# A change to a kernel

A Trainium2 kernel in raw Bass. Each change is traced through the code before it is run; then its result is given, and at the end why.

## The inputs

The reference program's inputs, by name, type and shape:

~~~text
L0_attn_x: float32 [8, 512, 128]
L0_attn_wq: float32 [128, 128]
L0_attn_wk: float32 [128, 128]
L0_attn_wv: float32 [128, 128]
L0_attn_wo: float32 [128, 128]
L0_attn_w1: float32 [128, 352]
L0_attn_w2: float32 [352, 128]
L0_attn_w3: float32 [128, 352]
L0_attn_ln1_g: float32 [128]
L0_attn_ln1_b: float32 [128]
L0_attn_ln2_g: float32 [128]
L0_attn_ln2_b: float32 [128]
L0_ffn_theta: float32 [128, 128]
L0_ffn_phi: float32 [128, 128]
L0_ffn_theta_noise: float32 [128, 128]
L0_ffn_phi_noise: float32 [128, 128]
~~~

## The kernel

This version passes the check below. Parts that the changes do not touch are left out, as marked.

~~~python
import math
import concourse.bass as bass
import concourse.mybir as mybir
import numpy as np
from contextlib import ExitStack
FP32 = mybir.dt.float32
BF16 = mybir.dt.bfloat16
ALU = mybir.AluOpType
ACT = mybir.ActivationFunctionType
AX = mybir.AxisListType.X
BATCH, SEQ, DIM = 8, 512, 128
HEADS = 16
HD = DIM // HEADS
HIDDEN = 352
P = 128
TILES = SEQ // P
PAIRS = HEADS // 2
QUADS = HEADS // 4
CHUNKS = [(0, 128), (128, 128), (256, 96)]
# ... lines 20 to 26 left out
SPLIT_ROWS = 16 * len(SLOTS_Q)
SHIFT_ROWS = SPLIT_ROWS + 1
K_DMAS, Q_DMAS = 16 * 3, 16 * 12
A_USES = 7
# ... lines 31 to 34 left out
def build(nc, x, cos_t, sin_t, wq, wk, wv, wo, w1, w2, w3, g1, b1, g2, b2,
          theta, phi, theta_n, phi_n, out):
    ctx = ExitStack()
    with ctx:
        def sb(name, shape, dt=FP32):
            return ctx.enter_context(nc.sbuf_tensor(name, shape, dt))
        def sem(name):
            return ctx.enter_context(nc.semaphore(name))
# ... lines 43 to 46 left out
        cos_sb = sb("cos_sb", [P, SEQ])
        sin_sb = sb("sin_sb", [P, SEQ])
        wqk = sb("wqk", [P, 4, P])
        wv_sb = sb("wv_sb", [P, P])
        wo_sb = sb("wo_sb", [P, P])
        w1_sb = sb("w1_sb", [P, HIDDEN])
        w3_sb = sb("w3_sb", [P, HIDDEN])
        w2_sb = sb("w2_sb", [P, 3, P])
        gb = sb("gb", [P, 4])
        raw = sb("raw", [P, 4, P])
        ang = sb("ang", [P, 2, P])
        turns = sb("turns", [P, 2, P])
# ... lines 59 to 75 left out
        n1T = sb("n1T", [P, SEQ])
        rot = sb("rot", [P, 2, 2, SEQ])
# ... lines 78 to 80 left out
        vaug = sb("vaug", [P, 2, TILES, HEADS, 32])
        qz = sb("qz", [P, 2, PAIRS, 2, SEQ], BF16)
        ks = sb("ks", [P, 2, PAIRS, SEQ], BF16)
# ... lines 84 to 98 left out
        n2T = sb("n2T", [P, SEQ])
        up = sb("up", [P, 3, SEQ])
        sg = sb("sg", [P, 5, SEQ])
        act_up = sb("act_up", [P, 3, SEQ])
        gated = sb("gated", [P, 3, SEQ])
        x2 = sb("x2", [P, TILES, P])
        n3 = sb("n3", [P, TILES, P])
        n3T = sb("n3T", [P, SEQ])
        t_sq = sb("t_sq", [P, TILES, 2 * P])
        t_z = sb("t_z", [P, TILES, P])
        x3 = sb("x3", [P, TILES, P])
        s_ps = ctx.enter_context(nc.psum_tensor("s_ps", [P, 3, 512], FP32))
        a_ps = ctx.enter_context(nc.psum_tensor("a_ps", [P, 2, 512], FP32))
# ... lines 112 to 120 stand in the diff
        spec_ready = sem("spec_ready")
        rot_ready = sem("rot_ready")
        x_in = sem("x_in")
        x_stats = sem("x_stats")
        x_mv = sem("x_mv")
        x_negm = sem("x_negm")
        x_lnvar = sem("x_lnvar")
        x_rstd = sem("x_rstd")
# ... lines 129 to 131 left out
        front_mm = sem("front_mm")
        front_dve = sem("front_dve")
# ... lines 134 to 174 left out
        tail_mm = sem("tail_mm")
        tail_dve = sem("tail_dve")
# ... lines 177 to 187 left out
        silu_u = sem("silu_u")
# ... lines 189 to 192 left out
        x2_rstd = sem("x2_rstd")
        n3_ready = sem("n3_ready")
        z2_ready = sem("z2_ready")
        lnz2 = sem("lnz2")
        mag2 = sem("mag2")
        x3_ready = sem("x3_ready")
        stored = sem("stored")
# ... lines 200 to 207 stand in the diff
            eng.sem_inc(waits_passed, 1)
        def batches(eng, first, body, tail):
            def peeled(b):
                body(b, b % 2, b + 2 <= last, b + 1 <= last, b >= 1, b >= 2)
            first()
            peeled(0)
            peeled(1)
            with eng.Fori(1, BATCH // 2 - 1) as pair:
                body(2 * pair, 0, True, True, True, True)
                body(2 * pair + 1, 1, True, True, True, True)
            peeled(last - 1)
            peeled(last)
# ... lines 220 to 234 stand in the diff
                    wait_alone(sp, x1_ready, f - 1)
                if not (isinstance(f, int) and f < 1):
                    wait_alone(sp, x_in, 16 * f)
                sp.dma_start(xt[:, p, :, :], x[f].rearrange("(t p) d -> p t d", p=P)).then_inc(x_in, 16)
            def stack(f, p):
                if not (isinstance(f, int) and f < 1):
                    wait_alone(sp, q_stacked, Q_DMAS * f)
                    wait_alone(sp, k_stacked, K_DMAS * f)
                def spill_q(part, s, n):
                    sp.wait_ge(s, n)
                    sp.dma_start(q_dram[part], parts[:, 0, part, :]).then_inc(q_spilled, 16)
                def spill_k(part, s, n):
                    sp.wait_ge(s, n)
                    sp.dma_start(k_dram[:, part], parts[:, 1, part, :]).then_inc(k_spilled, 16)
                def stack_q(part):
                    wait_alone(sp, q_spilled, 48 * f + 16 * (part + 1))
                    if part == 0 and not (isinstance(f, int) and f < 2):
                        sp.wait_ge(pv_done, 16 * (f - 1))
                    src = q_dram[part].rearrange("(s g d) n -> g d s n", g=2, d=HD)
                    for j in range(len(SLOTS_Q)):
                        for g in range(2) if SLOTS_Q[j] == part else ():
                            sp.dma_start(qz[16 * j + 8 * g:16 * j + 8 * g + 8, p, :, g, :], src[g]).then_inc(q_stacked, 16)
# ... lines 257 to 265 left out
                sp.wait_ge(k_spilled, 48 * (f + 1))
                for row, n in ((0, 3), (48, 2), (80, 1)):
                    sp.dma_start(ks[row:row + 16 * n, p, :, :],
                                 k_dram[:, 0:n].rearrange("s a r n -> (a r) s n")).then_inc(k_stacked, 16)
            def store(w):
                wait_alone(sp, x3_ready, w + 1)
                sp.dma_start(out[w].rearrange("(t p) d -> p t d", p=P), x3[:, :, :]).then_inc(stored, 16)
            def step(f, p):
                if not (isinstance(f, int) and f == last):
                    load_x(f + 1, 1 - p)
                stack(f, p)
# ... lines 277 to 282 stand in the diff
                step(2 * pair + 1, 1)
                step(2 * pair + 2, 0)
            step(last, 1)
            for w in range(BATCH - 3, BATCH):
                store(w)
            sp.wait_ge(stored, 16 * BATCH + 16)
        @block.gpsimd
        def _(pool):
# ... lines 291 to 298 stand in the diff
            nc.gpsimd.affine_select(out=causal_mask[:], in_=causal_mask[:], compare_op=ALU.is_ge, fill=NEG, base=0,
                                    pattern=[[0, 4], [-1, P]], channel_multiplier=1).then_inc(masks_made, 1)
            nc.gpsimd.affine_select(out=band_mask[:], in_=band_mask[:], compare_op=ALU.is_ge, fill=NEG, base=0,
                                    pattern=[[0, 2], [1, 2 * P]], channel_multiplier=-1).then_inc(consts_made, 1)
# ... lines 303 to 308 stand in the diff
                                                  ALU.add, ALU.mult)
                ins.then_inc(done, 1)
            def f_n0(f, p):
                pool.wait_ge(x_rstd, f + 1)
                wait_alone(pool, x_negm, f + 1)
                norm(n0, xt[:, p], f_negm[:, 0], f_rs[:, 0], n0_ready)
            def f_yn(f):
# ... lines 316 to 318 left out
            def f_y(f, p):
                norm(y[:, p], x1, f_negm[:, 1], f_rs[:, 1], y_ready)
                pool.wait_ge(y_ready, f + 1)
                nc.gpsimd.tensor_tensor(xy[:, p, :, :], x1[:, :, :], y[:, p, :, :], ALU.add).then_inc(xy_ready, 1)
            def f_rope(f, i):
                pool.wait_ge(front_dve, 6 * f + 3 + 2 * i)
                nc.gpsimd.tensor_tensor(roped[:, i, :], rot[:, i, 0, :], rot[:, i, 1, :], ALU.add).then_inc(roped_ready, 1)
            def f_resid_q(f):
                pool.wait_ge(high_ready, 2 * f + 1)
                nc.gpsimd.tensor_tensor(resid[:, 0, :], roped[:, 0, :], parts[:, 0, 0, :], ALU.subtract).then_inc(resid_q, 1)
            def f_low_q(f):
                pool.wait_ge(mid_ready, 2 * f + 1)
                pool.wait_ge(resid_q, f + 1)
                nc.gpsimd.tensor_tensor(parts[:, 0, 2, :], resid[:, 0, :], parts[:, 0, 1, :], ALU.subtract).then_inc(low_q, 1)
            def mask(b, s):
# ... lines 334 to 336 left out
                ins = nc.gpsimd.affine_select(out=own, in_=own, compare_op=ALU.is_ge, fill=0.0, base=0,
                                              pattern=[[0, 4], [1, P]], channel_multiplier=-1)
                if kt < 3:
                    nxt = prob[:, s % 4, :, :, P:2 * P].rearrange("p a g n -> p (a g) n")
                    ins = nc.gpsimd.affine_select(out=nxt, in_=nxt, compare_op=ALU.is_ge, fill=0.0, base=0,
                                                  pattern=[[0, 4], [-1, P]], channel_multiplier=1)
                ins.then_inc(masked, 1)
# ... lines 344 to 347 left out
            def t_u(w, c):
                pool.wait_ge(silu_s, 3 * w + c + 1)
                r = CHUNKS[c][1]
                nc.gpsimd.tensor_tensor(act_up[0:r, c, :], up[0:r, c, :], sg[0:r, 2 + c, :], ALU.mult).then_inc(silu_u, 1)
            def t_n3(w):
                pool.wait_ge(x2_rstd, w + 1)
                wait_alone(pool, x2_negm, w + 1)
# ... lines 355 to 360 stand in the diff
                f_resid_q(0)
                f_rope(0, 1)
                f_low_q(0)
                f_n0(1, 1)
            def body(b, p, has_early, has_front, has_tail, has_late):
                f, w = b + 1, b - 1
                for h in range(UNITS):
# ... lines 368 to 392 left out
            def tail():
                t_n3(last - 1)
                t_n2(last)
                for c in range(3):
                    t_u(last, c)
                t_n3(last)
            batches(pool, first, body, tail)
        @block.scalar
        def _(act):
            act.wait_ge(angles, 6)
            nc.scalar.activation(spec_w[:, 0:P], ang[:, 0, :], ACT.Sin).then_inc(spec_ready, 1)
            nc.scalar.activation(spec_w[:, P:2 * P], ang[:, 1, :], ACT.Sin).then_inc(spec_ready, 1)
            act.preload_act_table_set("natural_log_exp_and_others")
            def rsqrt(dst, tmp, var, lnsem, done, n):
                nc.scalar.activation(tmp, var, ACT.Ln, bias=eps_ap[:, 0:1]).then_inc(lnsem, 1)
                act.wait_ge(lnsem, n)
                nc.scalar.activation(dst, tmp, ACT.Exp, scale=-0.5).then_inc(done, 1)
            def magnitude(dst, tmp, z, lnsem, done, n):
                nc.scalar.activation(tmp, z, ACT.Ln, bias=eps_ap[:, 1:2]).then_inc(lnsem, 1)
                act.wait_ge(lnsem, n)
                nc.scalar.activation(dst, tmp, ACT.Exp, scale=0.5, bias=eps_ap[:, 2:3]).then_inc(done, 1)
# ... lines 414 to 416 left out
            def f_n0T(f):
                act.wait_ge(early_mm, 3 * f + 1)
                nc.scalar.activation(n0T[:, :], f_ps[:, :], ACT.Copy).then_inc(early_act, 1)
            def f_square(f, half):
                act.wait_ge(early_mm, 3 * f + 2 + half)
                nc.scalar.activation(f_sq[:, 2 * half:2 * half + 2, :].rearrange("p t n -> p (t n)"), f_ps[:, :],
# ... lines 423 to 426 left out
            def f_rs1(f):
                act.wait_ge(x1_mv, f + 1)
                rsqrt(f_rs[:, 1, :], f_ln[:, 1, :], f_mv[:, 1, :, 1], x1_lnvar, x1_rstd, f + 1)
            def f_rs2(f):
                act.wait_ge(vy_ready, f + 1)
                rsqrt(f_rs[:, 2, :], f_ln[:, 2, :], f_vyt[:, 1, :], vy_ln, vy_rstd, f + 1)
# ... lines 433 to 440 left out
            def maxT(a, c):
# ... lines 442 to 444 left out
                nc.scalar.activation(mxT[:, c % 2, :], a_ps[0:16, 1, 0:P], ACT.Copy, scale=-1.0).then_inc(maxT_out, 1)
            def shift(a, p, c):
                act.wait_ge(maxT_out, 4 * a + c + 1)
                dst = qz[SPLIT_ROWS:SHIFT_ROWS, p, 2 * c:2 * c + 2, :, :].rearrange("o s g n -> o (s g n)")
                act.dma_start(dst, mxT[:, c % 2, :]).then_inc(shift_in, 16)
            def exp(b, v):
# ... lines 451 to 455 left out
                bank = s_ps[:, v % 3, 0:2 * n].rearrange("p (g n) -> p g n", g=2)
                nc.scalar.activation(prob[:, (v // 2) % 4, v % 2, :, 0:n], bank, ACT.Exp, scale=SCALE).then_inc(exp_done, 1)
# ... lines 458 to 463 left out
            def t_sig(w, c):
                r = CHUNKS[c][1]
                act.wait_ge(tail_dve, 10 * w + 4 + c)
                nc.scalar.activation(sg[0:r, 0, :], up[0:r, c, :], ACT.Exp, scale=-1.0).then_inc(silu_e, 1)
# ... lines 468 to 474 left out
            def t_n3T(w):
                act.wait_ge(late_mm, 3 * w + 1)
                nc.scalar.activation(n3T[:, :], t_ps[:, :], ACT.Copy).then_inc(late_act, 1)
            def t_square(w, half):
                act.wait_ge(late_mm, 3 * w + 2 + half)
                nc.scalar.activation(t_sq[:, 2 * half:2 * half + 2, :].rearrange("p t n -> p (t n)"), t_ps[:, :],
                                     ACT.Square).then_inc(late_act, 1)
            def t_mag2(w):
                act.wait_ge(z2_ready, w + 1)
                magnitude(t_z[:, :, :], t_z[:, :, :], t_z[:, :, :], lnz2, mag2, w + 1)
            def first():
                for f in range(2):
                    f_rs0(f)
                    f_n0T(f)
# ... lines 489 to 503 stand in the diff
                    exp(b, h)
                    if h == 2 and has_tail:
                        o_copy(w, 3)
                    if h in (10, 18, 26):
                        o_copy(b, h // 8 - 1)
                    if h < 24 and h % 8 == MAXT_AT:
                        maxT(b, h // 8 + 1)
# ... lines 511 to 538 left out
                    if has_early:
# ... lines 540 to 547 left out
                        if h == 30:
                            f_rs1(b + 2)
                        if h == 31:
                            f_rs2(b + 2)
            def tail():
                o_copy(last, 3)
                t_n3T(last - 1)
                t_square(last - 1, 0)
                t_square(last - 1, 1)
                t_rs0(last)
                t_mag2(last - 1)
                for c in range(3):
                    t_sig(last, c)
                t_rs1(last)
                t_n3T(last)
                t_square(last, 0)
                t_square(last, 1)
                t_mag2(last)
# ... lines 566 to 599 stand in the diff
                ins.then_inc(s_st, 1)
                wait_alone(dve, s_st, n)
                for t in range(TILES):
                    ins = nc.vector.bn_aggr(mv[:, t, :], st[:, t, :])
                ins.then_inc(s_mv, 1)
                dve.wait_ge(s_mv, n)
                nc.vector.tensor_scalar(negm, mv[:, :, 0], -1.0, None, ALU.mult).then_inc(s_neg, 1)
            def f_stats0(f, p):
                dve.wait_ge(x_in, 16 * (f + 1))
                stats(xt[:, p], f_st[:, 0], f_mv[:, 0], f_negm[:, 0, :], x_stats, x_mv, x_negm, f + 1)
            def f_z1(f):
                dve.wait_ge(early_act, 3 * f + 3)
                nc.vector.tensor_tensor(f_z[:, :, :], f_sq[:, :, 0:P], f_sq[:, :, P:2 * P], ALU.add).then_inc(z1_ready, 1)
            def f_x1(f, p):
# ... lines 614 to 616 left out
                nc.vector.tensor_tensor(x1[:, :, :], xt[:, p, :, :], f_z[:, :, :], ALU.add).then_inc(x1_ready, 1)
                dve.wait_ge(x1_ready, f + 1)
                stats(x1, f_st[:, 1], f_mv[:, 1], f_negm[:, 1, :], x1_stats, x1_mv, x1_negm, f + 1)
            def f_vy(f):
                dve.wait_ge(x1_rstd, f + 1)
                nc.vector.tensor_tensor(f_vyt[:, 0, :], f_mv[:, 1, :, 1], f_rs[:, 1, :], ALU.mult).then_inc(vy_part, 1)
                dve.wait_ge(vy_part, f + 1)
                nc.vector.tensor_tensor(f_vyt[:, 1, :], f_vyt[:, 0, :], f_rs[:, 1, :], ALU.mult).then_inc(vy_ready, 1)
            def f_rs2(f):
                dve.wait_ge(vy_rstd, f + 1)
                nc.vector.tensor_tensor(f_rs[:, 3, :], f_rs[:, 1, :], f_rs[:, 2, :], ALU.mult).then_inc(rs2_ready, 1)
# ... lines 628 to 636 stand in the diff
                    dve.wait_ge(pv_done, 16 * (f - 1))
                nc.vector.tensor_copy(vaug[:, p, :, :, 0:HD].rearrange("p t h d -> p (t h) d"),
                                      f_ps[:, :].rearrange("p (a d) -> p a d", d=HD)).then_inc(front_dve, 1)
            def f_resid_k(f):
                dve.wait_ge(high_ready, 2 * f + 2)
                nc.vector.tensor_tensor(resid[:, 1, :], roped[:, 1, :], parts[:, 1, 0, :], ALU.subtract).then_inc(resid_k, 1)
            def f_low_k(f):
                dve.wait_ge(mid_ready, 2 * f + 2)
                nc.vector.tensor_tensor(parts[:, 1, 2, :], resid[:, 1, :], parts[:, 1, 1, :], ALU.subtract).then_inc(low_k, 1)
            def amax(a, c, j):
                dve.wait_ge(max_scores, A_USES * (4 * a + c) + j + 1)
                bank = a_ps[:, j % 2, :]
                if j == 0:
                    dst = mx[:, c % 2, :, :, 0]
                    src = bank.rearrange("p (s g n) -> p s g n", s=2, g=2)
                else:
                    t, pr = (j + 1) // 2, (j + 1) % 2
                    dst, src = mx[:, c % 2, pr, :, t], bank.rearrange("p (g n) -> p g n", g=2)
                nc.vector.tensor_reduce(dst, src, AX, ALU.max).then_inc(max_done, 1)
            def o_norm(b, c):
# ... lines 657 to 660 left out
                if c == 0 and not (isinstance(b, int) and b < 1):
                    dve.wait_ge(tail_mm, 10 * (b - 1) + 1)
                for t in range(TILES):
                    dst = attn[:, t, 32 * c:32 * c + 32].rearrange("p (h d) -> p h d", h=4)
                    ins = nc.vector.tensor_tensor(dst, oT[:, t, :, 0:HD],
                                                  rden[:, t, :].unsqueeze(2).to_broadcast([P, 4, HD]), ALU.mult)
                ins.then_inc(attn_done, 1)
            def t_attnT(w):
                dve.wait_ge(tail_mm, 10 * w + 1)
                nc.vector.tensor_copy(attnT[:, :], t_ps[:, :]).then_inc(tail_dve, 1)
            def t_h(w, p):
                wait_alone(dve, xy_ready, w + 1)
                dve.wait_ge(tail_mm, 10 * w + 2)
                nc.vector.tensor_tensor(h[:, :, :], t_ps[:, :].rearrange("p (t n) -> p t n", t=TILES),
                                        y[:, p, :, :], ALU.add)
                nc.vector.tensor_tensor(hx1[:, :, :], t_ps[:, :].rearrange("p (t n) -> p t n", t=TILES),
                                        xy[:, p, :, :], ALU.add).then_inc(tail_dve, 1)
                dve.wait_ge(tail_dve, 10 * w + 2)
                stats(h, t_st[:, 0], t_mv[:, 0], t_negm[:, 0, :], h_stats, h_mv, h_negm, w + 1)
# ... lines 680 to 694 stand in the diff
                    dve.wait_ge(x3_ready, w)
                nc.vector.tensor_tensor(x2[:, :, :], t_ps[:, :].rearrange("p (t n) -> p t n", t=TILES),
                                        hx1[:, :, :], ALU.add).then_inc(tail_dve, 1)
                dve.wait_ge(tail_dve, 10 * w + 10)
                stats(x2, t_st[:, 1], t_mv[:, 1], t_negm[:, 1, :], x2_stats, x2_mv, x2_negm, w + 1)
            def t_z2(w):
                dve.wait_ge(late_act, 3 * w + 3)
                nc.vector.tensor_tensor(t_z[:, :, :], t_sq[:, :, 0:P], t_sq[:, :, P:2 * P], ALU.add).then_inc(z2_ready, 1)
            def t_x3(w):
                dve.wait_ge(mag2, w + 1)
                dve.wait_ge(stored, 16 * w + 16)
# ... lines 706 to 728 stand in the diff
                    c, k = divmod(h, 8)
                    if c < 3 or has_front:
                        for j in (MAX_AT if c < 3 else MAX_AT_NEXT)[k]:
                            amax(*((b, c + 1) if c < 3 else (f, 0)), j)
                    if h == 3 and has_tail:
                        o_norm(w, 3)
                    if h in (11, 19, 27):
                        o_norm(b, h // 8 - 1)
                    if has_tail:
# ... lines 738 to 743 left out
                        if h in (11, 12, 13):
                            t_up(w, h - 11)
                        if h in (14, 16, 18):
                            t_gate(w, (h - 14) // 2)
# ... lines 748 to 754 left out
                    if has_front:
                        if h == 3:
                            f_n1T(f)
                        if h in (7, 8, 9, 10):
                            f_rot(f, (h - 7) // 2, (h - 7) % 2)
# ... lines 760 to 765 left out
                    if has_early:
# ... lines 767 to 772 left out
                        if h == 31:
                            f_vy(b + 2)
                            f_rs2(b + 2)
            def tail():
                o_norm(last, 3)
                t_attnT(last)
                t_h(last, last % 2)
                t_z2(last - 1)
# ... lines 781 to 789 stand in the diff
            batches(dve, first, body, tail)
# ... lines 791 to 801 stand in the diff
                ins.then_inc(done, 1)
            def spectral(dst, srcT, half, done):
                for i in range(2):
                    t = 2 * half + i
                    ins = mm(dst[:, i * 2 * P:(i + 1) * 2 * P], srcT[:, t * P:(t + 1) * P], spec_w[:, :],
                             start=True, stop=True)
                ins.then_inc(done, 1)
            def f_T0(f):
                pe.wait_ge(n0_ready, f + 1)
                if not (isinstance(f, int) and f < 1):
                    pe.wait_ge(front_dve, 6 * f)
                transposes(f_ps, n0, early_mm)
            def f_spec(f, half):
                pe.wait_ge(early_act, 3 * f + 1 + half)
                spectral(f_ps, n0T, half, early_mm)
            def f_T1(f):
# ... lines 818 to 826 stand in the diff
                    ins = mm(f_ps[:, t * P:(t + 1) * P], n1T[:, t * P:(t + 1) * P], wv_sb[:, :], start=True, stop=True)
                ins.then_inc(front_mm, 1)
            def amax(a, p, c, j):
                quad = 4 * a + c
                if c == 0 and j == 0:
                    pe.wait_ge(k_stacked, K_DMAS * (a + 1))
                    pe.wait_ge(q_stacked, Q_DMAS * (a + 1))
                first_ever = isinstance(a, int) and a == 0 and c == 0
                if j >= 2 or (j == 0 and not first_ever):
                    pe.wait_ge(max_done, A_USES * quad + max(j - 1, 0))
                if j == 1 and not first_ever:
                    pe.wait_ge(maxT_out, quad)
                bank = a_ps[:, j % 2, :]
                if j == 0:
                    mm(bank, ident_b[:, :], causal_mask[:].rearrange("p h n -> p (h n)"), start=True, stop=True)
                    for hh in range(4):
                        pr, g = 2 * c + hh // 2, hh % 2
                        ins = mm(bank[:, hh * P:(hh + 1) * P], qz[0:SPLIT_ROWS, p, pr, g, 0:P],
                                 ks[0:SPLIT_ROWS, p, pr, 0:P], start=False, stop=True, skip_group_check=True)
                else:
                    t, pr = (j + 1) // 2, 2 * c + (j + 1) % 2
                    mm(bank, ident_b[:, :], band_mask[:].rearrange("p h n -> p (h n)"), start=True, stop=True)
                    for g in range(2):
                        ins = mm(bank[:, g * 2 * P:(g + 1) * 2 * P], qz[0:SPLIT_ROWS, p, pr, g, t * P:(t + 1) * P],
                                 ks[0:SPLIT_ROWS, p, pr, (t - 1) * P:(t + 1) * P], start=False, stop=True,
                                 skip_group_check=True)
                ins.then_inc(max_scores, 1)
            def maxT(a, c):
                pe.wait_ge(max_done, A_USES * (4 * a + c + 1))
                nc.tensor.transpose(a_ps[0:16, 1, 0:P], mx[:, c % 2, :, :, :].rearrange("p s g t -> p (s g t)"),
                                    ident[:, :]).then_inc(maxT_mm, 1)
            def score(b, p, v):
# ... lines 859 to 864 left out
                mm(s_ps[:, v % 3, 0:2 * n], ks[0:SHIFT_ROWS, p, pr, kt * P:(kt + 1) * P],
                   qz[0:SHIFT_ROWS, p, pr, :, kt * P:kt * P + n], start=True, stop=True).then_inc(scores, 1)
            def pv(b, p, s):
# ... lines 868 to 872 left out
                for hh in range(4):
                    ins = mm(o_ps[32 * hh:32 * hh + 32, kt * P:kt * P + n], vaug[:, p, kt, 4 * c + hh, :],
                             prob[:, s % 4, hh // 2, hh % 2, 0:n], start=(kt == 0), stop=(kt == 3),
                             skip_group_check=True)
                ins.then_inc(pv_done, 1)
            def oT(b, c):
                pe.wait_ge(o_out, 4 * b + c + 1)
                for t in range(TILES):
                    ins = nc.tensor.transpose(o_ps[:, t * P:(t + 1) * P], o_sb[:, t * P:(t + 1) * P], ident[:, :])
                ins.then_inc(oT_mm, 1)
            def t_attn(w):
                pe.wait_ge(attn_done, 4 * w + 4)
                if not (isinstance(w, int) and w < 1):
                    pe.wait_ge(tail_dve, 10 * w)
                transposes(t_ps, attn, tail_mm)
            def t_wo(w):
                pe.wait_ge(tail_dve, 10 * w + 1)
                for t in range(TILES):
                    ins = mm(t_ps[:, t * P:(t + 1) * P], attnT[:, t * P:(t + 1) * P], wo_sb[:, :], start=True, stop=True)
                ins.then_inc(tail_mm, 1)
            def t_n2(w):
                pe.wait_ge(n2_ready, w + 1)
                if isinstance(w, int) and w < 1:
                    pe.wait_ge(tail_dve, 2)
# ... lines 897 to 914 stand in the diff
                if isinstance(w, int) and w == last:
                    pe.wait_ge(tail_dve, 10 * w + 10)
                else:
                    pe.wait_ge(tail_dve, 10 * w + 12)
                transposes(t_ps, n3, late_mm)
            def t_spec(w, half):
                pe.wait_ge(late_act, 3 * w + 1 + half)
                spectral(t_ps, n3T, half, late_mm)
# ... lines 923 to 938 stand in the diff
                    c, k = divmod(h, 8)
                    uses = MAX_AT[k] if c < 3 else MAX_AT_NEXT[k] if has_front else ()
                    a = (b, p, c + 1) if c < 3 else (f, 1 - p, 0)
                    score(b, p, h)
                    if h == 1 and has_tail:
                        pv(w, 1 - p, 15)
                    if k == MAXT_AT and c < 3 or k == MAXT_AT_NEXT and c == 3 and has_front:
                        maxT(a[0], a[2])
                    for j in uses[0:1]:
                        amax(*a, j)
                    if h == 3 and has_tail:
                        oT(w, 3)
                    if h in (11, 19, 27):
                        oT(b, h // 8 - 1)
                    if has_tail:
                        if h == 10:
                            t_n2(w)
                        if h in (11, 12, 13):
# ... lines 957 to 964 stand in the diff
                        if h in (8, 9):
                            t_spec(b - 2, h - 8)
                    for j in uses[1:]:
                        amax(*a, j)
                    if has_tail:
                        if h == 4:
                            t_attn(w)
                        if h == 5:
                            t_wo(w)
                    if has_front:
                        if h == 3:
                            f_T1(f)
                        if h in (7, 8, 9, 10):
                            f_proj(f, h - 7)
# ... lines 979 to 991 left out
            def tail():
                w, p = last, last % 2
                pv(w, p, 15)
                oT(w, 3)
                t_attn(w)
                t_wo(w)
                t_n3(w - 1)
                t_spec(w - 1, 0)
# ... lines 1000 to 1008 stand in the diff
            batches(pe, first, body, tail)
_INS = ['L0_attn_x', 'L0_attn_wq', 'L0_attn_wk', 'L0_attn_wv', 'L0_attn_wo', 'L0_attn_w1', 'L0_attn_w2', 'L0_attn_w3',
        'L0_attn_ln1_g', 'L0_attn_ln1_b', 'L0_attn_ln2_g', 'L0_attn_ln2_b', 'L0_ffn_theta', 'L0_ffn_phi',
        'L0_ffn_theta_noise', 'L0_ffn_phi_noise']
def rope_tables():
    freqs = (1.0 / np.float32(THETA) ** (np.arange(0, HD, 2, dtype=np.float32) / np.float32(HD))).astype(np.float32)
    angle = np.outer(freqs, np.arange(SEQ, dtype=np.float32)).astype(np.float32)
    rows = np.tile(np.repeat(angle, 2, axis=0), (HEADS, 1))
    return np.cos(rows).astype(np.float32), np.sin(rows).astype(np.float32)
def kernel(**inputs):
# ... lines 1019 to 1025 left out
    for name in _INS:
        a = np.ascontiguousarray(inputs[name])
        give(name, a.reshape(DIM, 1) if a.ndim == 1 else a)
    cos_t, sin_t = rope_tables()
    give("cos_table", cos_t)
    give("sin_table", sin_t)
    out = nc.dram_tensor("out", (BATCH, SEQ, DIM), FP32, kind="ExternalOutput").ap()
    a = {n.replace("L0_attn_", "").replace("L0_ffn_", ""): v for n, v in aps.items()}
    build(nc, a["x"], a["cos_table"], a["sin_table"], a["wq"], a["wk"], a["wv"], a["wo"], a["w1"], a["w2"], a["w3"],
          a["ln1_g"], a["ln1_b"], a["ln2_g"], a["ln2_b"], a["theta"], a["phi"], a["theta_noise"], a["phi_noise"], out)
    r = run(nc, [arrays], core_ids=[0])
    return r.results[0]["out"]
~~~

## The check

Each version is built for the chip and then run in the instruction-level simulator with its race detector on. The run must end, and the outputs must be finite and agree with the reference within bounds. A version can fail by a data race, a semaphore race, a deadlock, NaN or inf, wrong values, a read of memory that it has not written, or a refusal by the build. The simulator fills memory that was never written with NaN and refuses most reads of bytes that still belong to an earlier tile. The race detector takes semaphore waits and drains, with what follows from them, as order. Queue order serves between TensorE's matmuls and transposes, except in the row-tile case below; on another engine it does not order a compute instruction's write after an earlier compute instruction's read, whatever the distance. It also counts as data races, when nothing orders them, two engines on one PSUM bank and 32-partition quadrant, reads included; two matmuls from different row tiles of one tiling mode into one bank and quadrant; and two Pool instructions in which different Q7 cores both read or both write the same 16 partitions, the cores being counted from each operand's start partition. A wait on an engine's compute instruction covers its earlier compute instructions. Most reads of SBUF or PSUM bytes last written under another tensor's name are refused, padding included.

## Change 1, to the kernel above

~~~diff
--- before.py
+++ after.py
@@ -112,9 +112,13 @@
         o_ps = ctx.enter_context(nc.psum_tensor("o_ps", [P, 512], FP32))
         f_ps = ctx.enter_context(nc.psum_tensor("f_ps", [P, 512], FP32))
         t_ps = ctx.enter_context(nc.psum_tensor("t_ps", [P, 512], FP32))
-        weights_in = sem("weights_in")
+        angles_in = sem("angles_in")
+        qk_in = sem("qk_in")
+        front_in = sem("front_in")
+        tail_in = sem("tail_in")
         consts_made = sem("consts_made")
         masks_made = sem("masks_made")
+        ones_made = sem("ones_made")
         consts_dve = sem("consts_dve")
         angles = sem("angles")
         angle_step = sem("angle_step")
@@ -200,8 +204,9 @@
         waits_passed = sem("waits_passed")
         q_dram = nc.dram_tensor("q_dram", (3, P, SEQ), BF16).ap()
         k_dram = nc.dram_tensor("k_dram", (PAIRS, 3, 16, SEQ), BF16).ap()
+        FIRST_BANKS = (f_ps[:, :], s_ps[:, 0, :], s_ps[:, 1, :], s_ps[:, 2, :])
+        LAST_BANKS = (s_ps[:, 0, :], s_ps[:, 1, :], s_ps[:, 2, :], a_ps[:, 0, :], a_ps[:, 1, :], f_ps[:, :])
         block = ctx.enter_context(nc.Block())
-        N_WEIGHTS = 18
         last = BATCH - 1
         def wait_alone(eng, s, n):
             eng.wait_ge(s, n)
@@ -220,15 +225,17 @@
             tail()
         @block.sync
         def _(sp):
-            for dst, src in (
-                (raw[:, 0, :], theta), (raw[:, 1, :], theta_n), (raw[:, 2, :], phi), (raw[:, 3, :], phi_n),
-                (wqk[:, 0, :], wq), (wqk[:, 2, :], wk), (wv_sb[:, :], wv), (cos_sb[:, :], cos_t),
-                (sin_sb[:, :], sin_t), (wo_sb[:, :], wo), (w1_sb[:, :], w1), (w3_sb[:, :], w3),
-                (w2_sb[:, 0:2, :], w2[0:256, :].rearrange("(c p) d -> p c d", p=P)),
-                (w2_sb[0:96, 2, :], w2[256:352, :]),
-                (gb[:, 0:1], g1), (gb[:, 1:2], b1), (gb[:, 2:3], g2), (gb[:, 3:4], b2),
-            ):
-                sp.dma_start(dst, src).then_inc(weights_in, 16)
+            loads = (
+                (angles_in, raw[:, 0, :], theta), (angles_in, raw[:, 1, :], theta_n),
+                (angles_in, raw[:, 2, :], phi), (angles_in, raw[:, 3, :], phi_n),
+                (qk_in, wqk[:, 0, :], wq), (qk_in, wqk[:, 2, :], wk),
+                (front_in, gb[:, 0:1], g1), (front_in, gb[:, 1:2], b1),
+                (front_in, gb[:, 2:3], g2), (front_in, gb[:, 3:4], b2),
+                (front_in, cos_sb[:, :], cos_t), (front_in, sin_sb[:, :], sin_t), (front_in, wv_sb[:, :], wv),
+                (tail_in, wo_sb[:, :], wo), (tail_in, w1_sb[:, :], w1), (tail_in, w3_sb[:, :], w3),
+                (tail_in, w2_sb[:, 0:2, :], w2[0:256, :].rearrange("(c p) d -> p c d", p=P)),
+                (tail_in, w2_sb[0:96, 2, :], w2[256:352, :]),
+            )
             sp.sem_inc(stored, 16)
             def load_x(f, p):
                 if not (isinstance(f, int) and f < 2):
@@ -277,6 +284,10 @@
                 if not (isinstance(f, int) and f < 3):
                     store(f - 3)
             load_x(0, 0)
+            for done, dst, src in loads:
+                sp.dma_start(dst, src).then_inc(done, 16)
+            wait_alone(sp, consts_dve, 5)
+            wait_alone(sp, ones_made, 2)
             for f in range(3):
                 step(f, f % 2)
             with sp.Fori(1, BATCH // 2 - 1) as pair:
@@ -291,8 +302,6 @@
             for n, (t, v) in enumerate(((ident, 0.0), (ident_b, 0.0), (band_mask, 0.0), (causal_mask, 0.0))):
                 nc.gpsimd.memset(t[:], v).then_inc(consts_made, 1)
             pool.wait_ge(consts_made, 4)
-            nc.gpsimd.memset(ks[96:128, :, :, :], 1.0).then_inc(masks_made, 1)
-            pool.wait_ge(masks_made, 1)
             for t in (ident, ident_b):
                 nc.gpsimd.affine_select(out=t[:, :], in_=t[:, :], compare_op=ALU.not_equal, fill=1.0, base=0,
                                         pattern=[[-1, P]], channel_multiplier=1).then_inc(masks_made, 1)
@@ -303,6 +312,9 @@
             pool.wait_ge(consts_made, 5)
             nc.gpsimd.affine_select(out=band_mask[:], in_=band_mask[:], compare_op=ALU.is_ge, fill=NEG, base=P,
                                     pattern=[[0, 2], [-1, 2 * P]], channel_multiplier=1).then_inc(masks_made, 1)
+            def ones():
+                nc.gpsimd.memset(ks[:], 1.0).then_inc(ones_made, 1)
+                nc.gpsimd.memset(vaug[:], 1.0).then_inc(ones_made, 1)
             def norm(dst, src, negm, rs, done):
                 for t in range(TILES):
                     ins = nc.gpsimd.tensor_scalar(dst[:, t, :], src[:, t, :], negm[:, t:t + 1], rs[:, t:t + 1],
@@ -355,6 +367,7 @@
                 norm(n3, x2, t_negm[:, 1], t_rs[:, 1], n3_ready)
             def first():
                 f_n0(0, 0)
+                ones()
                 f_yn(0)
                 f_y(0, 0)
                 f_rope(0, 0)
@@ -489,15 +502,17 @@
                     f_square(f, 0)
                     f_square(f, 1)
                     f_mag1(f)
-                    f_rs1(f)
-                    f_rs2(f)
                     if f == 0:
+                        f_rs1(0)
+                        f_rs2(0)
                         f_high(0, 0)
                         f_mid(0, 0)
                         f_high(0, 1)
                         f_mid(0, 1)
                 maxT(0, 0)
                 shift(0, 0, 0)
+                f_rs1(1)
+                f_rs2(1)
             def body(b, p, has_early, has_front, has_tail, has_late):
                 f, w = b + 1, b - 1
                 for h in range(UNITS):
@@ -566,34 +581,35 @@
             batches(act, first, body, tail)
         @block.vector
         def _(dve):
-            nc.vector.memset(qz[:], 0.0).then_inc(consts_dve, 1)
-            nc.vector.memset(vaug[:], 1.0).then_inc(consts_dve, 1)
             for i, v in enumerate((EPS, TINY, math.log(0.5), 1.0)):
                 nc.vector.memset(eps_ap[:, i:i + 1], v).then_inc(consts_dve, 1)
-            dve.wait_ge(weights_in, 16 * N_WEIGHTS)
-            nc.vector.tensor_tensor(ang[:, 0, :], raw[:, 0, :], raw[:, 1, :], ALU.add).then_inc(angles, 1)
-            nc.vector.tensor_tensor(ang[:, 1, :], raw[:, 2, :], raw[:, 3, :], ALU.add).then_inc(angles, 1)
-            dve.wait_ge(angles, 2)
-            nc.vector.tensor_scalar(ang[:, 0, :], ang[:, 0, :], math.pi / 2, None, ALU.add).then_inc(angle_step, 1)
-            dve.wait_ge(angle_step, 1)
-            big = 1.5 * 2 ** 23
-            nc.vector.tensor_scalar(turns[:], ang[:], 1 / (2 * math.pi), big, ALU.mult, ALU.add).then_inc(angle_step, 1)
-            dve.wait_ge(angle_step, 2)
-            nc.vector.tensor_scalar(turns[:], turns[:], big, None, ALU.subtract).then_inc(angle_step, 1)
-            dve.wait_ge(angle_step, 3)
-            nc.vector.scalar_tensor_tensor(out=ang[:], in0=turns[:], scalar=-6.28125, in1=ang[:],
-                                           op0=ALU.mult, op1=ALU.add).then_inc(angle_step, 1)
-            dve.wait_ge(angle_step, 4)
-            nc.vector.scalar_tensor_tensor(out=ang[:], in0=turns[:], scalar=-(2 * math.pi - 6.28125), in1=ang[:],
-                                           op0=ALU.mult, op1=ALU.add).then_inc(angle_step, 1)
-            dve.wait_ge(angle_step, 5)
-            nc.vector.tensor_scalar(ang[:], ang[:], float(np.float32(3.1415925)), -float(np.float32(3.1415925)),
-                                    ALU.min, ALU.max).then_inc(angles, 4)
-            for i in (0, 2):
-                src = wqk[:, i, :].rearrange("p (j e) -> p j e", e=2)
-                dst = wqk[:, i + 1, :].rearrange("p (j e) -> p j e", e=2)
-                nc.vector.tensor_scalar(dst[:, :, 0], src[:, :, 1], -1.0, None, ALU.mult).then_inc(rot_ready, 1)
-                nc.vector.tensor_copy(dst[:, :, 1], src[:, :, 0]).then_inc(rot_ready, 1)
+            def setup_weights():
+                dve.wait_ge(angles_in, 16 * 4)
+                nc.vector.tensor_tensor(ang[:, 0, :], raw[:, 0, :], raw[:, 1, :], ALU.add).then_inc(angles, 1)
+                nc.vector.tensor_tensor(ang[:, 1, :], raw[:, 2, :], raw[:, 3, :], ALU.add).then_inc(angles, 1)
+                dve.wait_ge(angles, 2)
+                nc.vector.tensor_scalar(ang[:, 0, :], ang[:, 0, :], math.pi / 2, None, ALU.add).then_inc(angle_step, 1)
+                dve.wait_ge(angle_step, 1)
+                big = 1.5 * 2 ** 23
+                nc.vector.tensor_scalar(turns[:], ang[:], 1 / (2 * math.pi), big, ALU.mult, ALU.add).then_inc(angle_step, 1)
+                dve.wait_ge(angle_step, 2)
+                nc.vector.tensor_scalar(turns[:], turns[:], big, None, ALU.subtract).then_inc(angle_step, 1)
+                dve.wait_ge(angle_step, 3)
+                nc.vector.scalar_tensor_tensor(out=ang[:], in0=turns[:], scalar=-6.28125, in1=ang[:],
+                                               op0=ALU.mult, op1=ALU.add).then_inc(angle_step, 1)
+                dve.wait_ge(angle_step, 4)
+                nc.vector.scalar_tensor_tensor(out=ang[:], in0=turns[:], scalar=-(2 * math.pi - 6.28125), in1=ang[:],
+                                               op0=ALU.mult, op1=ALU.add).then_inc(angle_step, 1)
+                dve.wait_ge(angle_step, 5)
+                nc.vector.tensor_scalar(ang[:], ang[:], float(np.float32(3.1415925)), -float(np.float32(3.1415925)),
+                                        ALU.min, ALU.max).then_inc(angles, 4)
+                dve.wait_ge(qk_in, 16 * 2)
+                for i in (0, 2):
+                    src = wqk[:, i, :].rearrange("p (j e) -> p j e", e=2)
+                    dst = wqk[:, i + 1, :].rearrange("p (j e) -> p j e", e=2)
+                    nc.vector.tensor_scalar(dst[:, :, 0], src[:, :, 1], -1.0, None, ALU.mult).then_inc(rot_ready, 1)
+                    nc.vector.tensor_copy(dst[:, :, 1], src[:, :, 0]).then_inc(rot_ready, 1)
+                nc.vector.memset(qz[:], 0.0).then_inc(consts_dve, 1)
             def stats(src, st, mv, negm, s_st, s_mv, s_neg, n):
                 for t in range(TILES):
                     ins = nc.vector.bn_stats(st[:, t, :], src[:, t, :])
@@ -628,9 +644,9 @@
             def f_n1T(f):
                 dve.wait_ge(front_mm, 6 * f + 1)
                 nc.vector.tensor_scalar(n1T[:, :], f_ps[:, :], gb[:, 0:1], gb[:, 1:2], ALU.mult, ALU.add).then_inc(front_dve, 1)
-            def f_rot(f, i, j):
+            def f_rot(f, i, j, bank=None):
                 dve.wait_ge(front_mm, 6 * f + 2 + 2 * i + j)
-                nc.vector.tensor_tensor(rot[:, i, j, :], f_ps[:, :], (sin_sb if j else cos_sb)[:, :], ALU.mult).then_inc(front_dve, 1)
+                nc.vector.tensor_tensor(rot[:, i, j, :], f_ps[:, :] if bank is None else bank, (sin_sb if j else cos_sb)[:, :], ALU.mult).then_inc(front_dve, 1)
             def f_v(f, p):
                 dve.wait_ge(front_mm, 6 * f + 6)
                 if not (isinstance(f, int) and f < 2):
@@ -680,15 +696,15 @@
             def t_n2T(w):
                 dve.wait_ge(tail_mm, 10 * w + 3)
                 nc.vector.tensor_scalar(n2T[:, :], t_ps[:, :], gb[:, 2:3], gb[:, 3:4], ALU.mult, ALU.add).then_inc(tail_dve, 1)
-            def t_up(w, c):
+            def t_up(w, c, bank=None):
                 r = CHUNKS[c][1]
                 dve.wait_ge(tail_mm, 10 * w + 4 + c)
-                nc.vector.tensor_scalar(up[0:r, c, :], t_ps[0:r, :], -43.0, None, ALU.max).then_inc(tail_dve, 1)
-            def t_gate(w, c):
+                nc.vector.tensor_scalar(up[0:r, c, :], (t_ps if bank is None else bank)[0:r, :], -43.0, None, ALU.max).then_inc(tail_dve, 1)
+            def t_gate(w, c, bank=None):
                 r = CHUNKS[c][1]
                 dve.wait_ge(tail_mm, 10 * w + 7 + c)
                 dve.wait_ge(silu_u, 3 * w + c + 1)
-                nc.vector.tensor_tensor(gated[0:r, c, :], t_ps[0:r, :], act_up[0:r, c, :], ALU.mult).then_inc(tail_dve, 1)
+                nc.vector.tensor_tensor(gated[0:r, c, :], (t_ps if bank is None else bank)[0:r, :], act_up[0:r, c, :], ALU.mult).then_inc(tail_dve, 1)
             def t_x2(w):
                 dve.wait_ge(tail_mm, 10 * w + 10)
                 if not (isinstance(w, int) and w < 1):
@@ -706,23 +722,26 @@
                 nc.vector.tensor_tensor(x3[:, :, :], x2[:, :, :], t_z[:, :, :], ALU.add).then_inc(x3_ready, 1)
             def first():
                 f_stats0(0, 0)
+                setup_weights()
                 f_z1(0)
                 f_x1(0, 0)
                 f_vy(0)
                 f_rs2(0)
+                dve.wait_ge(front_in, 16 * 7)
                 f_n1T(0)
                 for i in range(4):
-                    f_rot(0, i // 2, i % 2)
+                    f_rot(0, i // 2, i % 2, FIRST_BANKS[i])
+                dve.wait_ge(ones_made, 2)
                 f_v(0, 0)
                 f_resid_k(0)
                 f_low_k(0)
                 f_stats0(1, 1)
                 f_z1(1)
+                for j in range(A_USES):
+                    amax(0, 0, j)
                 f_x1(1, 1)
                 f_vy(1)
                 f_rs2(1)
-                for j in range(A_USES):
-                    amax(0, 0, j)
             def body(b, p, has_early, has_front, has_tail, has_late):
                 f, w = b + 1, b - 1
                 for h in range(UNITS):
@@ -781,9 +800,9 @@
                 t_n2T(last)
                 t_x3(last - 1)
                 for c in range(3):
-                    t_up(last, c)
+                    t_up(last, c, LAST_BANKS[c])
                 for c in range(3):
-                    t_gate(last, c)
+                    t_gate(last, c, LAST_BANKS[3 + c])
                 t_x2(last)
                 t_z2(last)
                 t_x3(last)
@@ -791,11 +810,7 @@
         @block.tensor
         def _(pe):
             mm = nc.tensor.matmul
-            pe.wait_ge(masks_made, 5)
-            pe.wait_ge(consts_dve, 6)
-            pe.wait_ge(weights_in, 16 * N_WEIGHTS)
-            pe.wait_ge(rot_ready, 4)
-            pe.wait_ge(spec_ready, 2)
+            pe.wait_ge(masks_made, 4)
             def transposes(dst, src, done):
                 for t in range(TILES):
                     ins = nc.tensor.transpose(dst[:, t * P:(t + 1) * P], src[:, t, :], ident[:, :])
@@ -818,9 +833,9 @@
                 pe.wait_ge(yn_ready, f + 1)
                 pe.wait_ge(early_act, 3 * f + 3)
                 transposes(f_ps, yn, front_mm)
-            def f_proj(f, i):
-                pe.wait_ge(front_dve, 6 * f + 1 + i)
-                mm(f_ps[:, :], wqk[:, i, :], n1T[:, :], start=True, stop=True).then_inc(front_mm, 1)
+            def f_proj(f, i, bank=None):
+                pe.wait_ge(front_dve, 6 * f + 1 + (i if bank is None else 0))
+                mm(f_ps[:, :] if bank is None else bank, wqk[:, i, :], n1T[:, :], start=True, stop=True).then_inc(front_mm, 1)
             def f_v(f):
                 pe.wait_ge(front_dve, 6 * f + 5)
                 for t in range(TILES):
@@ -897,18 +912,17 @@
                 else:
                     pe.wait_ge(late_act, 3 * w)
                 transposes(t_ps, n2, tail_mm)
-            def t_ffn(w, i):
+            def t_ffn(w, i, bank=None):
                 at, r = CHUNKS[i % 3]
-                pe.wait_ge(tail_dve, 10 * w + 3 + i)
-                mm(t_ps[0:r, :], (w3_sb if i >= 3 else w1_sb)[:, at:at + r], n2T[:, :], start=True, stop=True).then_inc(tail_mm, 1)
-            def t_w2(w, half):
-                if half == 0:
-                    pe.wait_ge(tail_dve, 10 * w + 9)
-                for t in (2 * half, 2 * half + 1):
-                    for c, (_, r) in enumerate(CHUNKS):
-                        ins = mm(t_ps[:, t * P:(t + 1) * P], gated[0:r, c, t * P:(t + 1) * P], w2_sb[0:r, c, :],
-                                 start=(c == 0), stop=(c == 2))
-                if half == 1:
+                pe.wait_ge(tail_dve, 10 * w + 3 + (i if bank is None else 0))
+                mm((t_ps if bank is None else bank)[0:r, :], (w3_sb if i >= 3 else w1_sb)[:, at:at + r], n2T[:, :], start=True, stop=True).then_inc(tail_mm, 1)
+            def t_w2(w, c):
+                pe.wait_ge(tail_dve, 10 * w + 7 + c)
+                r = CHUNKS[c][1]
+                for t in range(TILES):
+                    ins = mm(t_ps[:, t * P:(t + 1) * P], gated[0:r, c, t * P:(t + 1) * P], w2_sb[0:r, c, :],
+                             start=(c == 0 and t == 0), stop=(c == 2), skip_group_check=True)
+                if c == 2:
                     ins.then_inc(tail_mm, 1)
             def t_n3(w):
                 pe.wait_ge(n3_ready, w + 1)
@@ -923,16 +937,21 @@
             def first():
                 for f in range(2):
                     f_T0(f)
+                    if f == 0:
+                        pe.wait_ge(spec_ready, 2)
                     f_spec(f, 0)
                     f_spec(f, 1)
                     if f == 0:
                         f_T1(0)
+                        pe.wait_ge(rot_ready, 4)
                         for i in range(4):
-                            f_proj(0, i)
+                            f_proj(0, i, FIRST_BANKS[i])
                         f_v(0)
                 for j in range(A_USES):
                     amax(0, 0, 0, j)
                 maxT(0, 0)
+                pe.wait_ge(ones_made, 2)
+                pe.wait_ge(tail_in, 16 * 5)
             def body(b, p, has_early, has_front, has_tail, has_late):
                 f, w = b + 1, b - 1
                 for h in range(UNITS):
@@ -957,8 +976,11 @@
                             t_ffn(w, h - 11)
                         if h in (14, 16, 18):
                             t_ffn(w, 3 + (h - 14) // 2)
-                        if h in (19, 20):
-                            t_w2(w, h - 19)
+                        if h == 19:
+                            t_w2(w, 0)
+                            t_w2(w, 1)
+                        if h == 20:
+                            t_w2(w, 2)
                     if has_late:
                         if h == 7:
                             t_n3(b - 2)
@@ -1000,9 +1022,9 @@
                 t_spec(w - 1, 1)
                 t_n2(w)
                 for i in range(6):
-                    t_ffn(w, i)
-                t_w2(w, 0)
-                t_w2(w, 1)
+                    t_ffn(w, i, LAST_BANKS[i])
+                for c in range(3):
+                    t_w2(w, c)
                 t_n3(w)
                 t_spec(w, 0)
                 t_spec(w, 1)
~~~

### Trace

1. The diff in order.
 - Semaphores: `weights_in` is replaced by `angles_in`, `qk_in`, `front_in` and `tail_in`, and `ones_made` is new.
 - `FIRST_BANKS` and `LAST_BANKS` name existing PSUM banks of `f_ps`, `s_ps` and `a_ps`.
 - SP loads `x[0]` first, then the 18 weights, then waits on `consts_dve` 5 and `ones_made` 2.
 - Pool drops the `ks[96:128]` memset and gains `ones()` over all of `ks` and `vaug`.
 - ACT moves `f_rs1(1)` and `f_rs2(1)` after `shift(0, 0, 0)`.
 - DVE puts the angle work and the `qz` memset into `setup_weights()`, gives `f_rot`, `t_up` and `t_gate` a `bank`, and moves `amax(0, 0, j)` before `f_x1(1, 1)`.
 - PE replaces its opening waits by later ones and gives `f_proj` and `t_ffn` a `bank`.
 - PE's `t_w2` is cut by chunk `c` in place of halves; units 19 and 20 and `tail()` follow.

2. Do the weight counts match? `angles_in` has 4 loads (64), `qk_in` 2 (32), `front_in` 4 + 3 = 7 (112), `tail_in` 5 (80). The waits are 16 * 4, 16 * 2, 16 * 7 and 16 * 5. Every wait asks for the full total of its semaphore, so partial DMA increments cannot satisfy one early.

3. Does PE read a weight too soon? `wqk` is read after `pe.wait_ge(rot_ready, 4)`, which DVE reaches only past `qk_in`. `wv_sb` is read in `f_v(0)` after `front_dve` 5, and DVE increments that past `front_in`. `spec_w` is behind `spec_ready` 2. `wo_sb`, `w1_sb`, `w3_sb` and `w2_sb` come after `tail_in` 80. The masks: two identities, the final `band_mask` and the final `causal_mask` give `masks_made` 4.

4. Are the constant fills ordered before the data that overwrites them? `consts_dve` gets four `eps_ap` increments and one for `qz`, so SP's 5 means all of them. `ones_made` 2 means both Pool memsets are done. SP starts stacking into `qz` and `ks` only after both, and DVE waits `ones_made` 2 before `f_v(0, 0)` writes `vaug`. ACT reads `eps_ap` after `angles` 6, incremented by later DVE instructions, and a wait covers the engine's earlier ones.

5. Can the prologue lock up? DVE needs `x[0]`, then the weights; SP issues both before it waits. Pool's `f_n0(0, 0)` needs `x_rstd`, from ACT after `angles` 6, which DVE gives after `f_stats0(0, 0)`. `ones()` follows and waits for nothing. ACT's `maxT(0, 0)` needs the DVE reductions, now ahead of `f_x1(1, 1)`; `f_rs1(1)` comes after it on ACT, as DVE's `f_x1(1, 1)` comes after `amax`. No cycle shows in the printed lines.

6. First banks: `f_proj(0, i)` waits only for `n1T` (`front_dve` 1) and writes `f_ps` and the three `s_ps` banks, all distinct. `f_rot` reads the matching bank after `front_mm` 2 + i. `f_v(0)` reuses `f_ps` after `front_dve` 5, so all four reads are over. Closed by that wait, and the later scores inherit it on PE.

7. Flags of the new `t_w2`. `start=(c == 0 and t == 0)`: the output has 128 partitions, so the clear covers the whole 2 KiB bank on all four quadrants. The Trainium skill's PSUM page says a matmul without the first flag overwrites where the bit is clear and adds where it is set. So c = 0, t = 1..3 overwrite and c = 1, 2 add. The sums are right, provided nothing else needs the bank meanwhile.

8. Does anything else need the bank? `tail_dve` for batch w counts 1 attnT, 2 h, 3 n2T, 4–6 `t_up`, 7–9 `t_gate`, 10 x2. `t_w2` now has `pe.wait_ge(tail_dve, 10 * w + 7 + c)`, where the removed code had `10 * w + 9` before its first matmul.
 In `tail()`, `t_gate(last, c, LAST_BANKS[3 + c])` reads `a_ps` and `f_ps`, so `t_ps` is free after n2T and the weaker wait suffices.

9. In `body` no bank is passed. Take b = 1, w = 0. At h = 18 PE runs `t_ffn(0, 5)`: it waits `tail_dve` 8 and writes `t_ps[0:96, :]`, raising `tail_mm` to 9. DVE's `t_gate(0, 2)` waits `tail_mm` 9 and `silu_u` 3, reads `t_ps[0:96, :]`, and raises `tail_dve` to 9. At h = 19 PE runs `t_w2(0, 0)`: it waits `tail_dve` 7, already passed when `t_ffn(0, 5)` saw 8. Its matmuls write all of `t_ps` on partitions 0–127. Nothing in that function holds them until 9. `t_w2(0, 1)` waits 8, also already met; only `t_w2(0, 2)` at h = 20 waits 9.

10. Does another PE wait between the two supply the order? `score(b, p, 19)` depends on ACT's exps; `oT(b, 1)` waits `o_out`, from ACT. `amax` at h = 19 before `t_w2` is only `uses[0:1]`, and it waits for reductions up to j - 2; on DVE these are at units up to 18, where the amax loop stands ahead of `t_gate`. Reductions before the gate do not cover it. `uses[1:]` at h = 19 comes after `t_w2`. If `maxT` falls there, its reductions are likewise earlier ones. Some wait bodies and PE's early block are left out, but a printed chain to `t_gate(0, 2)` does not exist.

11. Consequence: PE's write and DVE's read of `t_ps`, one bank and quadrants 0–2, are unordered. The skill's PSUM page makes this both a bank collision and lost data, since the gate could read w2 partial sums. The middle trips, through `Fori`, repeat it for each w up to last - 1.

12. Last banks: `s_ps` follows `pv(last, 15)`, after all exps; `a_ps` follows the final reductions and `maxT`; `f_ps` was last read by DVE and ACT work before `tail_dve` 10 * last + 3. No second fault is evident.

13. Forecast: the prologue should run; the first fault met should be the data race on `t_ps` between `t_w2(w, 0)` and `t_gate(w, 2)` in the steady-state body, at w = 0. Wrong values are possible behind it, but the detector should report the race first. The left-out wait lines are the remaining uncertainty.

Verdict before the run: it fails with a data race (chance of passing: 5 in 100).

### Result

The version failed with a data race.

~~~text
PsumBankConflict: PSUM bank conflict (core 0): DVE READ(t_ps) and the earlier PE WRITE(t_ps) both use PSUM bank 7, partitions 0-31, and nothing orders them: the earlier instruction is PE instruction #447 and engine DVE is only synchronized with PE instructions through #427.
Prior Instruction I-4871 :  PE Matmult out=[dt.float32@t_ps_set+384:[[512, 128], [1, 128]]] in=[dt.float32@w2_sb_set+128:[[384, 128], [1, 128]], dt.float32@gated_set+896:[[1536, 128], [1, 128]]] start_tensor_calc=False stop_tensor_calc=False tile_size=(128, 128) tile_position=(0, 0) 
Current Instruction I-3091 : DVE TensorTensor wait:S[silu_u]>=3 out=[dt.float32@gated_set+1024:[[1536, 96], [1, 512]]] in=[dt.float32@t_ps_set:[[512, 96], [1, 512]], dt.float32@act_up_set+1024:[[1536, 96], [1, 512]]] op=AluOpType.mult  update:S[tail_dve]++1
~~~

## Trying a fix

Steps 9 and 11 found it. The earlier instruction, PE #447, is `t_w2(0, 1)` at t = 3 (`w2_sb` +128, `gated` +896); the current one is DVE's `t_gate(0, 2)` (`gated` +1024, `silu_u` 3). A shared `t_ps` needs count 9; only `last` has separate banks.

~~~diff
--- before.py
+++ after.py
@@ -918,5 +918,8 @@
                 mm((t_ps if bank is None else bank)[0:r, :], (w3_sb if i >= 3 else w1_sb)[:, at:at + r], n2T[:, :], start=True, stop=True).then_inc(tail_mm, 1)
             def t_w2(w, c):
-                pe.wait_ge(tail_dve, 10 * w + 7 + c)
+                if isinstance(w, int) and w == last:
+                    pe.wait_ge(tail_dve, 10 * w + 7 + c)
+                else:
+                    pe.wait_ge(tail_dve, 10 * w + 9)
                 r = CHUNKS[c][1]
                 for t in range(TILES):
~~~

Count 9 is raised by `t_gate(w, 2)`, so every w2 matmul in the body follows the last gate read. The gates never wait for w2, and count 10 needs `tail_mm` 10, so no deadlock or semaphore race follows; the original waited for 9 at the same unit. The tail keeps its per-chunk waits. The remaining risk is a hidden fault in the last banks or in the single-start accumulation, which step 7 and step 12 judge sound. Chance of passing: 87 in 100.

The patched version passed the check.

The pass confirms that a wait for count 9 in `body` orders the gate read before the w2 writes, and the per-chunk waits in `tail()` ran clean; the patched version was not run on a chip. The patch cures the fault. It gives up the early start of w2 chunks 0 and 1 in `body`, which the shared bank does not allow. No other printed place needs mending.

## Why change 1 failed

The deciding rule is in the check: two engines on one PSUM bank and 32-partition quadrant need an order between them. A different chunk or a different column of the bank does not supply it. Before the change, `pe.wait_ge(tail_dve, 10 * w + 9)` stood ahead of the first w2 matmul and gave that order.

The Trainium skill's PSUM page says such overlap raises PSUM_COLLISION and mostly returns wrong data to the reader, so on a chip the run would end with that error whenever the two coincide (not run there).

The trace in hindsight. The forecast was right. Steps 8 and 9 decided it, and they hold: the weaker wait, `t_ffn(0, 5)` having already seen 8, and the bank shared in `body`. Step 13 names `t_w2(w, 0)`, while the message names `t_w2(0, 1)`; step 9 had listed both. Step 11 is loose on one point: the `Fori` trips cover b = 2 to 5, so w = 1 to 4, and the peeled last two batches repeat the fault for w = 5 and 6. Step 10's claim about reductions "at units up to 18" rested on `MAX_AT`, whose values are left out; the message settles that doubt for the conclusion, since it says "nothing orders them". Step 12 found no second fault, and the patched version, which keeps the last-bank code, passed.

To carry over. When a wait is split per chunk because consumers were moved to separate banks, check each call site that still uses the shared bank: its first write to a quadrant must be ordered after the earlier reads of that quadrant, here by count 9 and not 7.
